# A change to a kernel

A Trainium2 kernel in Tile for eight cores. Each change is traced through the code before it is run; then its result is given, and at the end why.

## The inputs

From the reference program:

~~~python
kernel_name = 'mk_macaron_d1_jaxref_r8_d86179'
~~~

The reference program's inputs, by name, type and shape, before any split over the cores:

~~~text
L0_attn_x: bfloat16 [2, 1024, 128]
L0_attn_W_kv_down: bfloat16 [128, 128]
L0_attn_W_k_up: bfloat16 [128, 128]
L0_attn_W_v_up: bfloat16 [128, 128]
L0_attn_W_q: bfloat16 [128, 128]
L0_attn_W_q_rope: bfloat16 [128, 32]
L0_attn_W_k_rope: bfloat16 [128, 32]
L0_attn_W_o: bfloat16 [128, 128]
L0_ffn_gate_weight: bfloat16 [32, 128]
L0_ffn_gate_up_proj: bfloat16 [32, 192, 128]
L0_ffn_down_proj: bfloat16 [32, 128, 96]
~~~

## The kernel

This version passes the check below. Parts that the changes do not touch are left out, as marked.

~~~python
import numpy as np
import ml_dtypes
import concourse.bass as bass
from concourse import mybir
BF = mybir.dt.bfloat16
F = mybir.dt.float32
I32 = mybir.dt.int32
H = mybir.dt.float16
ACT = mybir.ActivationFunctionType
OP = mybir.AluOpType
AX = mybir.AxisListType
GROUPS = [list(range(8))]
P = 128
SCALE = 1.0 / float(np.sqrt(40.0))
BIG = -30000.0
SAFE = 60.0
EPS = 1e-5
def input_shard_spec():
    c = ("core_a", "core_b", "hbm")
    return {"L0_ffn_gate_up_proj": (c, None, None), "L0_ffn_down_proj": (c, None, None)}
def _tables():
    inv = 1.0 / 10000.0 ** (np.arange(0, 32, 2, dtype=np.float32) / 32)
# ... lines 23 to 26 left out
    il = np.arange(16)
# ... lines 28 to 55 left out
def ln(nc, wk, x, xn, epst, mhalf):
    st = wk.tile([P, 6], F, name="ln_st")
    mv = wk.tile([P, 2], F, name="ln_mv")
    rs = wk.tile([P, 1], F, name="ln_rs")
    nc.vector.bn_stats(out=st[:], in_=x)
    nc.vector.bn_aggr(out=mv[:], in_=st[:])
    nc.gpsimd.tensor_scalar(out=rs[:], in0=mv[:, 1:2], scalar1=EPS, scalar2=None, op0=OP.add)
    nc.gpsimd.tensor_tensor(out=rs[:], in0=rs[:], in1=mhalf, op=OP.pow)
    nc.vector.tensor_scalar(out=xn, in0=x, scalar1=mv[:, 0:1], scalar2=rs[:], op0=OP.subtract, op1=OP.mult)
def load(tc, s, ins, cp):
    nc = tc.nc
    pcf_h, pcb_h, cb_h = [nc.inline_tensor(a, name=n) for a, n in zip(_tables(), ("t_pcf", "t_pcb", "t_cb"))]
    s.xb = cp.tile([P, 2, P], BF, name="xb")
    s.cb = cp.tile([P, 276], BF, name="cb")
    s.pcf = cp.tile([P, 264], F, name="pcf")
    s.pcb = cp.tile([P, P], BF, name="pcb")
    s.gw = cp.tile([32, P], BF, name="gw")
    s.wg = cp.tile([P, 2, 3, P], BF, name="wg")
    s.dn = cp.tile([P, 4, 96], BF, name="dn")
    s.wd = cp.tile([P, P], BF, name="wd")
    s.up = cp.tile([P, 288], BF, name="up")
    s.wq = cp.tile([P, P], BF, name="wq")
    s.wqr = cp.tile([P, 32], BF, name="wqr")
    s.wop = cp.tile([P, 4, P], BF, name="wop")
    gu = ins["L0_ffn_gate_up_proj"]
    for g, eng in enumerate((nc.scalar, nc.sync)):
        eng.dma_start(out=s.wg[:, g, :, :], in_=gu[:, g * 96:(g + 1) * 96, :].rearrange("e (kj s) d -> e kj s d", s=3))
    pid = nc.sync.partition_id()
    nc.sync.dma_start(out=s.xb[:], in_=ins["L0_attn_x"].rearrange("b (i c) d -> i b c d", c=8)[:, :, bass.ds(pid, 1), :])
    s.warm = cp.tile([P, 1], F, name="warm")
    s.cf = cp.tile([P, P], F, name="cf")
    nc.vector.memset(s.warm[:], 0.0)
    nc.scalar.activation(out=s.warm[:], in_=s.warm[:], func=ACT.Silu)
# ... lines 89 to 99 left out
    s.mhalf = cp.tile([P, 1], F, name="mhalf")
# ... lines 101 to 103 left out
    s.idt = cp.tile([P, P], BF, name="idt")
    nc.vector.tensor_copy(out=s.idt[:], in_=s.cf[:])
    s.one = cp.tile([P, P], BF, name="one")
    nc.vector.memset(s.one[:], 1.0)
    nc.vector.memset(s.wop[:].rearrange("p a b -> p (a b)").bitcast(F), 0.0)
    s.idb = s.idt[:]
    s.onesb = s.one[:]
    s.ub = s.cb[:, 0:128]
# ... lines 112 to 114 left out
def load_late(tc, ins, s):
    wo = ins["L0_attn_W_o"].rearrange("(g h r) d -> h r g d", h=4, r=8)
    for h in range(4):
        tc.nc.sync.dma_start(out=s.wop[h * 32:h * 32 + 8, :, :], in_=wo[h])
def bcast(tc, dst, src, pat, view=None, stream=None):
    with tc.collective(replica_groups=GROUPS, shared_outs=[dst], sems=1, stream=stream) as cc:
        (recv,) = cc.sems
        n = cc.remote_dma_broadcast_einops(dst if view is None else view, src, remote_sem=recv, repeat=pat)
        cc.wait_inc(recv, n, acquire=[dst])
def route_local(nc, s, wk, ps, xnt32, mask, em, rec):
    pl = ps.tile([P, 32], F, tag="misc", name="pl")
    nc.tensor.matmul(pl[:], lhsT=xnt32, rhs=s.gt[:], start=True, stop=True)
    lg = wk.tile([P, 32], F, name="lg")
    m8 = wk.tile([P, 8], F, name="m8")
    rep = wk.tile([P, 32], F, name="rep")
    sm = wk.tile([P, 1], F, name="sm")
# ... lines 131 to 134 left out
    nm = wk.tile([P, 1], F, name="nm")
    th = wk.tile([P, 32], F, name="th")
    td = wk.tile([P, 32], F, name="td")
# ... lines 138 to 145 left out
def route_global(nc, s, wk, ps, mall, b, em, wexp):
    pp = ps.tile([P, 32], F, tag="misc", name="pp")
    seq = [(s.lm[:, r, :], mall(r, b)) for r in range(8)]
    if b:
        seq += [(s.onesb, mall(r, 0)) for r in range(8)]
    for k, (a, m) in enumerate(seq):
        nc.tensor.matmul(pp[:], lhsT=a, rhs=m, start=(k == 0), stop=(k == len(seq) - 1))
    wkx = wk.tile([P, 32, 4], H, name="wkx")
    nc.vector.scalar_tensor_tensor(out=wkx[:], in0=pp[:, :, None].to_broadcast([P, 32, 4]), scalar=127.5, in1=em[:, :, None].to_broadcast([P, 32, 4]), op0=OP.is_lt, op1=OP.mult)
    pe = ps.tile([P, P], F, tag="misc", name="pe")
    nc.tensor.matmul(pe[:], lhsT=wkx[:].rearrange("p e k -> p (e k)"), rhs=s.idb, start=True, stop=True)
    nc.scalar.copy(out=wexp, in_=pe[:])
def chunk_w(s, gu, j):
    return s.wt[:].rearrange("p r f -> p (r f)")[:, bass.ds(gu * 24 + j, P, step=48)]
def general(tc, s, outs):
    nc = tc.nc
    with tc.sbuf_pool(name="g_c", bufs=1) as gp, tc.sbuf_pool(name="g_w", bufs=2) as wk, tc.psum_pool(name="g_ps", bufs=2) as ps:
        xt = gp.tile([P, 2, P], F, name="g_x")
        nc.vector.tensor_copy(out=xt[:], in_=s.xb[:])
        def lnt(b, xnt, xnt32=None):
            xn = wk.tile([P, P], F, name="g_xn")
            ln(nc, wk, xt[:, b, :], xn[:], None, s.mhalf[:])
            pt = ps.tile([P, P], F, tag="misc", name="g_pt")
            nc.tensor.transpose(pt[:], xn[:], s.cf[:])
            nc.scalar.copy(out=xnt, in_=pt[:])
            if xnt32 is not None:
                nc.vector.tensor_copy(out=xnt32, in_=pt[:])
        def moe():
            mask = gp.tile([P, 2, 32], BF, name="g_mask")
            mall = gp.tile([P, 8, 2, 32], BF, name="g_mall")
            em = gp.tile([P, 2, 32], F, name="g_em")
            rec = gp.tile([P, 2], F, name="g_rec")
            xnt = gp.tile([P, 2, P], H, name="g_xnt")
            for b in range(2):
                x32 = wk.tile([P, P], F, name="g_x32")
# ... lines 181 to 183 left out
            for b in range(2):
                wexp = wk.tile([P, P], H, name="g_wexp")
                route_global(nc, s, wk, ps, lambda r, bb: mall[:, r, bb, :], b, em[:, b, :], wexp[:])
                hw = wk.tile([P, 24, P], BF, name="g_hw")
                for j in range(24):
                    pgu = ps.tile([P, 2, P], F, tag="misc", name="g_pgu")
                    for gu in range(2):
                        nc.tensor.matmul(pgu[:, gu, :], lhsT=chunk_w(s, gu, j), rhs=xnt[:, b, :], start=True, stop=True)
                    sg = wk.tile([P, P], BF, name="g_sg")
                    h = wk.tile([P, P], BF, name="g_h")
# ... lines 194 to 196 left out
                po = ps.tile([P, P], F, tag="misc", name="g_po")
# ... lines 198 to 200 left out
        def attn():
            iv = gp.tile([P, 8, P], F, name="g_iv")
            cv = gp.tile([P, 1], F, name="g_cv")
# ... lines 204 to 206 left out
            kl = gp.tile([P, 2, 2, P], H, name="g_kl")
            ql = gp.tile([P, 2, 2, P], H, name="g_ql")
            vl = gp.tile([P, 2, P], H, name="g_vl")
            ka = gp.tile([P, 8, 2, 2, P], H, name="g_ka")
            va = gp.tile([P, 8, 2, P], H, name="g_va")
            for b in range(2):
                xnt = wk.tile([P, P], H, name="g_xa")
                lnt(b, xnt[:])
                for base, dst in ((0, kl), (3, ql)):
                    pk = ps.tile([P, 3, P], F, tag="misc", name="g_pk")
                    for a in range(3):
                        nc.tensor.matmul(pk[:, a, :], lhsT=s.wkq[:, base + a, :], rhs=xnt[:], start=(a == 0), stop=(a == 2), skip_group_check=True)
                    ms = wk.tile([P, P], F, name="g_ms")
                    nk = wk.tile([P, 2, P], F, name="g_nk")
# ... lines 221 to 223 left out
                pv = ps.tile([P, P], F, tag="misc", name="g_pv")
# ... lines 225 to 228 left out
            for b in range(2):
                at = wk.tile([P, 16, 32], BF, name="g_at")
                nc.vector.memset(at[:], 0.0)
                for h in range(16):
                    g, h4 = h // 4, h % 4
                    a, r0 = g // 2, (g % 2) * 64
                    qh = wk.tile([P, P], H, name="g_qh")
                    nc.vector.tensor_mul(qh[r0:r0 + 64], ql[r0:r0 + 64, b, a, :], s.mq[r0:r0 + 64, h4:h4 + 1].to_broadcast([64, P]))
                    sc = wk.tile([P, 8, P], F, name="g_sc")
                    for c4 in range(2):
                        pq = ps.tile([P, 4, P], F, tag="misc", name="g_pq")
                        nc.tensor.matmul(pq[:], lhsT=qh[r0:r0 + 64], rhs=ka[r0:r0 + 64, c4 * 4:c4 * 4 + 4, b, a, :], start=True, stop=True)
                        nc.vector.tensor_add(sc[:, c4 * 4:c4 * 4 + 4, :], pq[:], iv[:, c4 * 4:c4 * 4 + 4, :])
                    mx = wk.tile([P, 1], F, name="g_mx")
                    nc.vector.tensor_reduce(out=mx[:], in_=sc[:], axis=AX.XY, op=OP.max)
                    nc.vector.tensor_scalar(out=mx[:], in0=mx[:], scalar1=-1.0, scalar2=None, op0=OP.mult)
                    w = wk.tile([P, 8, P], BF, name="g_w")
                    sm = wk.tile([P, 1], F, name="g_sm")
                    nc.scalar.activation(out=w[:], in_=sc[:], func=ACT.Exp, scale=1.0, bias=mx[:], accum_out=sm[:])
                    pw = ps.tile([P, 8, P], BF, tag="misc", name="g_pw")
                    for c in range(8):
                        nc.tensor.transpose(pw[:, c, :], w[:, c, :], s.idb)
                    wt = wk.tile([P, 8, P], BF, name="g_wt")
                    nc.vector.tensor_copy(out=wt[:], in_=pw[:])
                    po = ps.tile([P, 8], F, tag="misc", name="g_pav")
# ... lines 254 to 257 left out
                pa = ps.tile([P, 4, P], BF, tag="misc", name="g_pa")
                for g in range(4):
                    nc.tensor.transpose(pa[:, g, :], at[:, 4 * g:4 * g + 4, :].rearrange("p a b -> p (a b)"), s.idb)
                att = wk.tile([P, 4, P], BF, name="g_att")
                nc.vector.tensor_copy(out=att[:], in_=pa[:])
                po2 = ps.tile([P, P], F, tag="misc", name="g_po2")
# ... lines 264 to 269 left out
        for b in range(2):
            fb = wk.tile([P, P], BF, name="g_fb")
            fa = gp.tile([P, 8, P], BF, name=f"g_fa{b}")
            nc.vector.tensor_copy(out=fb[:], in_=xt[:, b, :])
            bcast(tc, fa[:], fb[:], "R p d -> S p R d")
            nc.sync.dma_start(out=outs[0][b].rearrange("(i c) d -> i c d", c=8), in_=fa[:])
def route_local(nc, s, wk, ps, xnt32, mask, em, rec):
    softmax, fin = route_mask(nc, s, wk, ps, xnt32, mask)
    softmax()
    fin(em, rec)
def route_mask(nc, s, wk, ps, xnt32, mask):
    pl = ps.tile([P, 32], F, tag="misc", name="pl")
    nc.tensor.matmul(pl[:], lhsT=xnt32, rhs=s.gt[:], start=True, stop=True)
    m8 = wk.tile([P, 8], F, name="m8")
    lg = wk.tile([P, 32], F, name="lg")
    rep = wk.tile([P, 32], F, name="rep")
    nc.vector.max(out=m8[:], in_=pl[:])
    nc.vector.tensor_copy(out=lg[:], in_=pl[:])
    nc.vector.match_replace(out=rep[:], in_to_replace=m8[:], in_values=lg[:], imm_value=-3.0e38)
    nc.vector.tensor_tensor(out=mask, in0=rep[:], in1=lg[:], op=OP.not_equal)
    nm = wk.tile([P, 1], F, name="nm")
    th = wk.tile([P, 32], F, name="th")
    nc.vector.tensor_scalar(out=nm[:], in0=m8[:, 0:1], scalar1=-0.5, scalar2=None, op0=OP.mult)
    def softmax():
        nc.scalar.activation(out=th[:], in_=lg[:], func=ACT.Tanh, scale=0.5, bias=nm[:])
    def fin(em, rec):
        td = wk.tile([P, 32], F, name="td")
        sm = wk.tile([P, 1], F, name="sm")
        nc.vector.tensor_scalar(out=td[:], in0=th[:], scalar1=-1.0, scalar2=1.0, op0=OP.mult, op1=OP.add)
        nc.vector.reciprocal(out=td[:], in_=td[:])
        nc.vector.scalar_tensor_tensor(out=td[:], in0=th[:], scalar=1.0, in1=td[:], op0=OP.add, op1=OP.mult)
        nc.vector.scalar_tensor_tensor(out=em, in0=td[:], scalar=1.0, in1=mask, op0=OP.mult, op1=OP.mult, accum_out=sm[:])
        nc.vector.reciprocal(out=rec, in_=sm[:])
    return softmax, fin
def route_select(nc, s, wk, mall, b):
    ms = wk.tile([P, 8, 32], BF, name="msel")
    nc.vector.tensor_mul(ms[:], mall(slice(0, 8), b), s.ltx[:])
    return ms
def route_count(nc, s, wk, ps, mall, b, em, ms):
    pp = ps.tile([P, 32], F, tag="misc", name="pp")
    seq = [(s.ub, mall(r, b)) for r in range(8)]
    if b:
        seq += [(s.onesb, mall(r, 0)) for r in range(8)]
    seq += [(s.idb, ms[:, r, :]) for r in range(8)]
    for k, (a, m) in enumerate(seq):
        nc.tensor.matmul(pp[:], lhsT=a, rhs=m, start=(k == 0), stop=(k == len(seq) - 1))
    wkx = wk.tile([P, 32, 4], H, name="wkx")
    nc.vector.scalar_tensor_tensor(out=wkx[:], in0=pp[:, :, None].to_broadcast([P, 32, 4]), scalar=127.5, in1=em[:, :, None].to_broadcast([P, 32, 4]), op0=OP.is_lt, op1=OP.mult)
    return wkx
def route_expand(nc, s, ps, wkx, wexp):
    pe = ps.tile([P, P], F, tag="misc", name="pe")
    nc.tensor.matmul(pe[:], lhsT=wkx[:].rearrange("p e k -> p (e k)"), rhs=s.idb, start=True, stop=True)
    nc.scalar.copy(out=wexp, in_=pe[:])
def route_global(nc, s, wk, ps, mall, b, em, wexp):
    wkx = route_count(nc, s, wk, ps, mall, b, em, route_select(nc, s, wk, mall, b))
    route_expand(nc, s, ps, wkx, wexp)
def chunk_w(s, gu, j):
    return s.wt[j // 8][:].rearrange("p r f -> p (r f)")[:, bass.ds(gu * 8 + j % 8, P, step=16)]
def chunk_d(s, j):
    return s.dt[:, (j % 8) * 3 + j // 8, :]
def rope_k(nc, wk, cs, n, m, out):
    ms = wk.tile([P, P], H, name="ms")
    nk = wk.tile([P, 2, P], H, name="nk")
    nc.vector.tensor_mul(ms[:], m, cs[:, 1, :])
    nc.vector.tensor_mul(nk[:], n, cs[:, 0:1, :].to_broadcast([P, 2, P]))
    for a in range(2):
        nc.vector.tensor_add(out(a), nk[:, a, :].rearrange("p (kb il) -> p kb il", il=16), ms[:].rearrange("p (kb il) -> p kb il", il=16))
def rope_q(nc, wk, cs, n, m, out):
    mq = wk.tile([P, P], H, name="mq")
    nq = wk.tile([P, 2, P], H, name="nq")
    nc.vector.tensor_mul(mq[:], m, cs[:, 1, :])
    nc.vector.tensor_mul(nq[:], n, cs[:, 0:1, :].to_broadcast([P, 2, P]))
    nc.vector.tensor_add(out, nq[:], mq[:, None, :].to_broadcast([P, 2, P]))
class Attention:
    def __init__(self, nc, tc, s, cp, wk, ps, cc, b, sems):
        self.nc, self.tc, self.s, self.wk, self.ps, self.cc, self.b = nc, tc, s, wk, ps, cc, b
        self.kl = cp.tile([P, 2, P], H, name=f"kl{b}")
        self.vl = cp.tile([P, P], H, name=f"vl{b}")
        self.ql = cp.tile([P, 2, P], H, name=f"ql{b}")
        self.qblk = cp.tile([P, 2, 4, P], H, name=f"qblk{b}")
        self.kall = [cp.tile([P, 8, P], H, name=f"kall{b}{a}") for a in range(2)]
        self.vall = cp.tile([P, 8, P], H, name=f"vall{b}")
        self.vaug = cp.tile([P, 8, 16, 32], H, name=f"vaug{b}")
        self.st = cp.tile([P, 4], F, name=f"st{b}")
        self.ns = 3 if b else 1
        self.sall = cp.tile([P, 8, self.ns], F, name=f"sall{b}")
        self.smx = cp.tile([P, self.ns], F, name=f"smx{b}")
        self.sct = cp.tile([P, 1], F, name=f"sct{b}")
        self.sems = sems
        self.tiles = []
# ... lines 360 to 363 left out
        self.av = None
        self.live = {}
    def dsts(self):
        return [t[:] for t in (*self.kall, self.vall, self.sall)]
    def kview(self, a):
        return self.kl[:, a, :].rearrange("p (il kb) -> p kb il", kb=8)
    def send_k(self, a):
        gather(self.cc, self.sems[a], self.kall[a][:], self.kl[:, a, :], "R p f -> S p R f")
    def send_v(self):
        gather(self.cc, self.sems[2], self.vall[:], self.vl[:].rearrange_multi_partition("(kb il) d -> kb il d", il=16), "R kb il d -> S R il kb d",
               view=self.vall[:].rearrange_multi_partition("(r il) kb d -> r il kb d", il=16))
    def norms(self, k, eng):
        nc = self.nc
        src = (self.kl, self.ql)[k]
        sq = self.wk.tile([P, 2, P], BF, name="sq")
        eng.tensor_mul(sq[:], src[:], src[:])
        pn = self.ps.tile([P, 2, P], F, tag="misc", name="pn")
        nc.tensor.matmul(pn[:], lhsT=self.s.onesb, rhs=sq[:], start=True, stop=True)
        return pn
    def largest(self, k, pn):
        k = self.ns if k else 0
        self.nc.vector.tensor_reduce(out=self.st[:, k:k + 1], in_=pn[:], axis=AX.XY, op=OP.max)
    def send_stats(self):
        gather(self.cc, self.sems[3], self.sall[:], self.st[:, 0:self.ns], "R p f -> S p R f")
    def spread_q(self):
        for a in range(2):
            self.nc.vector.tensor_mul(self.qblk[:, a].rearrange("p h (x t) -> p h x t", t=32), self.ql[:, a, :].rearrange("p (x t) -> p x t", t=32)[:, None].to_broadcast([P, 4, 4, 32]),
                                      self.s.mqx.rearrange("p (h t) -> p h t", t=32)[:, :, None, :].to_broadcast([P, 4, 4, 32]))
    def bound(self):
        nc = self.nc
        nc.vector.tensor_reduce(out=self.smx[:], in_=self.sall[:].rearrange("p r f -> p f r"), axis=AX.X, op=OP.max)
        nc.vector.tensor_scalar(out=self.sct[:], in0=self.smx[:, 0:1], scalar1=self.st[:, self.ns:self.ns + 1], scalar2=SAFE * SAFE, op0=OP.mult, op1=OP.is_le)
    def fill_v(self):
        for half in range(2):
            self.nc.gpsimd.tensor_copy(out=self.vaug[:, 4 * half:4 * half + 4, :, 0:8], in_=self.vall[:, 4 * half:4 * half + 4, :].rearrange("p k (h r) -> p k h r", r=8))
    def scores(self, n):
        nc, s = self.nc, self.s
        sc = self.ps.tile([P, 2, 512], F, tag="sc", name="sc", bufs=2)
        wt = self.wk.tile([P, 2, 512], BF, name="wt", bufs=3)
        lay, off = [], 0
        for kb, a in self.tiles[n]:
            nq = P - 16 * kb
            lay.append((kb, a, off, nq))
            off += 4 * nq
        for k, (kb, a, off, nq) in enumerate(lay):
            for gp in range(2):
                r = slice(64 * gp, 64 * gp + 64)
                o = sc[:, gp, off:off + 4 * nq].rearrange("p (h q) -> p h q", h=4)
                nc.tensor.matmul(o, lhsT=self.kall[a][:].rearrange("p r f -> p (r f)")[r, bass.ds(kb, P, step=8)], rhs=self.qblk[r, a, :, 16 * kb:P], start=(k == 0), stop=False, skip_group_check=True, tile_position=(64 * gp, 0))
        for k, (kb, a, off, nq) in enumerate(lay):
            for gp in range(2):
                r = slice(64 * gp, 64 * gp + 64)
                o = sc[:, gp, off:off + 4 * nq].rearrange("p (h q) -> p h q", h=4)
                nc.tensor.matmul(o[:, :, 0:16], lhsT=s.pcb[r, :], rhs=s.mrhs[r, None, :].to_broadcast([64, 4, 16]), start=False, stop=(k == len(lay) - 1), skip_group_check=True, tile_position=(64 * gp, 0))
        nc.scalar.activation(out=wt[:], in_=sc[:], func=ACT.Exp, scale=self.sct[:])
        self.live[n] = (wt, lay)
    def values(self, n):
        nc = self.nc
        wt, lay = self.live.pop(n)
        if self.av is None:
            self.av = self.ps.tile([P, 4, P], F, tag="av", name=f"av{self.b}", bufs=2)
        for k, (kb, a, off, nq) in enumerate(lay):
            for gp in range(2):
                g = 2 * a + gp
                for h in range(4):
                    nc.tensor.matmul(self.av[32 * h:32 * h + 32, g, 16 * kb:P], lhsT=self.vaug[:, kb, 4 * g + h, :], rhs=wt[:, gp, off + h * nq:off + (h + 1) * nq],
                                     start=(n == 0 and k == 0 and gp == 0), stop=(n == len(self.tiles) - 1 and k == len(lay) - 1 and gp == 1), skip_group_check=True, tile_position=(0, 32 * h))
    def finish(self, xin, xout):
        for _ in self.finish_steps(xin, xout):
            pass
    def finish_steps(self, xin, xout):
        nc, s, wk = self.nc, self.s, self.wk
        t1 = wk.tile([P, 16, 32], F, name="t1")
        nc.vector.transpose(out=t1[:].rearrange("p a b -> p (a b)"), in_=self.av[:].rearrange("p a b -> p (a b)"))
        yield
        rc = wk.tile([P, 16], F, name="rc")
        nc.vector.reciprocal(out=rc[:], in_=t1[:, :, 8])
        nc.vector.tensor_mul(s.apad[:, :, 0:8], t1[:, :, 0:8], rc[:, :, None].to_broadcast([P, 16, 8]))
        yield
        at = wk.tile([P, 512], H, name="at")
        nc.vector.transpose(out=at[:], in_=s.apad[:].rearrange("p a b -> p (a b)"))
        yield
        po = self.ps.tile([P, P], F, tag="misc", name="pwo")
        for g in range(4):
            nc.tensor.matmul(po[:], lhsT=at[:, g * P:(g + 1) * P], rhs=s.wop[:, g, :], start=(g == 0), stop=(g == 3))
        nc.vector.tensor_add(xout, po[:], xin)
        yield
class Moe:
    def __init__(self, nc, s, cp, wk, ps, tag):
        self.nc, self.s, self.wk, self.ps = nc, s, wk, ps
        self.h = cp.tile([P, 24, P], H, name="h" + tag)
        self.hw = cp.tile([P, 24, P], H, name="hw" + tag)
        self.wexp = cp.tile([P, P], H, name="wexp" + tag)
        self.em = cp.tile([P, 32], F, name="em" + tag)
        self.rec = cp.tile([P, 1], F, name="rec" + tag)
        self.pend = {}
    def hidden(self, q, xnt, act=False):
        nc = self.nc
        pg = self.ps.tile([P, 2, 4, P], F, tag="sc", name="sc_gu", bufs=2)
        for gu in range(2):
            for j in range(4):
                nc.tensor.matmul(pg[:, gu, j, :], lhsT=chunk_w(self.s, gu, 4 * q + j), rhs=xnt, start=(j == 0), stop=(j == 3), skip_group_check=True)
        if act:
            sg = self.wk.tile([P, 4, P], H, name="sgh")
            uu = self.wk.tile([P, 4, P], H, name="uuh")
            nc.scalar.activation(out=sg[:], in_=pg[:, 0], func=ACT.Silu)
            nc.scalar.copy(out=uu[:], in_=pg[:, 1])
            self.pend[q] = (uu[:], sg[:])
        else:
            sg = self.wk.tile([P, 4, P], F, name="sg")
            nc.scalar.activation(out=sg[:], in_=pg[:, 0], func=ACT.Silu)
            self.pend[q] = (pg[:, 1], sg[:])
    def mul(self, q):
        u, sg = self.pend.pop(q)
        self.nc.vector.tensor_mul(self.h[:, 4 * q:4 * q + 4, :], u, sg)
    def weigh(self, q, pool=False):
        (self.nc.gpsimd if pool else self.nc.vector).tensor_mul(self.hw[:, 4 * q:4 * q + 4, :], self.h[:, 4 * q:4 * q + 4, :], self.wexp[:, None, :].to_broadcast([P, 4, P]))
    def down(self, q):
        if q == 0:
            self.po = self.ps.tile([P, P], F, tag="misc", name="po")
        for j in range(4 * q, 4 * q + 4):
            self.nc.tensor.matmul(self.po[:], lhsT=self.hw[:, j, :], rhs=chunk_d(self.s, j), start=(j == 0), stop=(j == 23))
    def add(self, xin, xout):
        self.nc.vector.scalar_tensor_tensor(out=xout, in0=self.po[:], scalar=self.rec[:], in1=xin, op0=OP.mult, op1=OP.add)
def gather(cc, sem, dst, src, pat, view=None):
    n = cc.remote_dma_broadcast_einops(dst if view is None else view, src, remote_sem=sem, repeat=pat)
    cc.wait_inc(sem, n, acquire=[dst])
def fast(tc, s, ins, outs, cp, wk, ps):
    nc = tc.nc
    s.apad = cp.tile([P, 16, 32], H, name="apad")
    x1 = cp.tile([P, P], F, name="x1")
    x2 = cp.tile([P, P], F, name="x2")
    fb = [cp.tile([P, P], BF, name=f"fb{b}") for b in range(2)]
    fa = [cp.tile([P, 8, P], BF, name=f"fa{b}") for b in range(2)]
    s.wt = [cp.tile([P, 8, 256], BF, name=f"wt{k}") for k in range(3)]
    wtl = cp.tile([P, 3, 16, 2, 8], BF, name="wtl")
    s.dt = cp.tile([P, 24, P], BF, name="dt")
    dtp = cp.tile([P, 3, P], BF, name="dtp")
    s.gt = cp.tile([P, 32], F, name="gt")
    s.ltx = cp.tile([P, 8, 32], BF, name="ltx")
    s.wkq = cp.tile([P, 6, P], H, name="wkq")
    s.wv = cp.tile([P, P], H, name="wv")
    mask = [cp.tile([P, 32 + k], BF, name=f"mask{k}") for k in range(2)]
    mall = [cp.tile([P, 8, 32 + k], BF, name=f"mall{k}") for k in range(2)]
    m1, m3 = (Moe(nc, s, cp, wk, ps, k) for k in "13")
    at = {}
    ones = float(np.array([0x3C003C00], np.uint32).view(np.float32)[0])
    def stats(x, tag):
        st = wk.tile([P, 6], F, name="ln_st")
        mv = cp.tile([P, 2], F, name="mv_" + tag)
        nc.vector.bn_stats(out=st[:], in_=x)
        nc.vector.bn_aggr(out=mv[:], in_=st[:])
        return mv
    def rstd(mv, tag):
        rs = cp.tile([P, 1], F, name="rs_" + tag)
        nc.gpsimd.tensor_scalar(out=rs[:], in0=mv[:, 1:2], scalar1=EPS, scalar2=None, op0=OP.add)
        nc.gpsimd.tensor_tensor(out=rs[:], in0=rs[:], in1=s.mhalf[:], op=OP.pow)
        return rs
    def norm(x, mv, rs):
        xn = wk.tile([P, P], F, name="xn")
        nc.vector.tensor_scalar(out=xn[:], in0=x, scalar1=mv[:, 0:1], scalar2=rs[:], op0=OP.subtract, op1=OP.mult)
        return xn
    def flip(xn):
        pt = ps.tile([P, P], F, tag="misc", name="ptx")
        nc.tensor.transpose(pt[:], xn[:], s.cf[:])
        return pt
    def f16(pt, tag, copy):
        xnt = cp.tile([P, P], H, name="xnt_" + tag)
        copy(out=xnt[:], in_=pt[:])
        return xnt
    def f32(pt, tag):
        x32 = cp.tile([P, P], F, name="x32_" + tag)
        nc.vector.tensor_copy(out=x32[:], in_=pt[:])
        return x32
    def emit(b, sem):
        gather(cc, sem, fa[b][:], fb[b][:], "R p d -> S p R d")
        nc.sync.dma_start(out=outs[0][b].rearrange("(i c) d -> i c d", c=8), in_=fa[b][:])
    a1 = Attention(nc, tc, s, cp, wk, ps, None, 1, None)
    a0 = Attention(nc, tc, s, cp, wk, ps, None, 0, None)
    shared = [t[:] for t in (*s.wt, s.dt, *mall, *fa)] + a1.dsts() + a0.dsts()
    dtl = nc.dram_tensor("down_t", [P, 3, P], BF)
    with tc.collective(replica_groups=GROUPS, shared_outs=shared, sems=16) as cc, tc.manual_schedule():
        S = list(cc.sems)
        a1.cc = a0.cc = cc
        a1.sems, a0.sems = S[8:12], S[12:16]
# ... lines 549 to 553 left out
        def wflip(k, copy):
            pw = ps.tile([P, 2, 16, 8], BF, tag="misc", name="pw")
            for g in range(2):
                nc.tensor.transpose(pw[:, g, :, :].rearrange("p a b -> p (a b)"), s.wg[:, g, k, :], s.idb)
            copy(out=wtl[:, k].rearrange("p e g j -> p g e j"), in_=pw[:])
            gather(cc, S[k], s.wt[k][:], wtl[:, k].rearrange("p e g j -> p (e g j)"), "R p f -> S p R f")
        dw = ps.tile([P, 4, P], F, tag="av", name="dw", bufs=2)
        def keep_warm(n):
            for k in range(n):
                nc.tensor.matmul(dw[:, 0, :], lhsT=s.idb, rhs=s.idb, start=True, stop=True)
        keep_warm(11)
        wflip(0, nc.vector.tensor_copy)
        mva = stats(s.xb[:, 0, :], "a")
        rsa = rstd(mva, "a")
        keep_warm(2)
# ... lines 569 to 571 left out
        pg = ps.tile([P, 32], BF, tag="misc", name="pg")
        nc.tensor.transpose(pg[:], s.gw[:], s.idb[0:32, 0:32])
        nc.scalar.copy(out=s.gt[:], in_=pg[:])
        keep_warm(8)
        mvc = stats(s.xb[:, 1, :], "c")
        rsc = rstd(mvc, "c")
        dnv = s.dn[:].rearrange("p e f -> p (e f)")
        pd = ps.tile([P, 3, P], BF, tag="misc", name="pd")
        for k in range(3):
            nc.tensor.transpose(pd[:, k, :], dnv[:, bass.ds(k, P, step=3)], s.idb)
        nc.scalar.mul(out=dtp[:], in_=pd[:], mul=0.5)
        keep_warm(8)
        xa = norm(s.xb[:, 0, :], mva, rsa)
        pt = flip(xa)
        xnta = f16(pt, "a", nc.scalar.copy)
        x32a = f32(flip(xa), "a")
        wdt = cp.tile([P, P], BF, name="wdt")
        pw = ps.tile([P, P], BF, tag="misc", name="pwd")
        nc.tensor.transpose(pw[:], s.wd[:], s.idb)
        nc.scalar.copy(out=wdt[:], in_=pw[:])
        keep_warm(6)
        xc = norm(s.xb[:, 1, :], mvc, rsc)
        nc.sync.dma_start(out=dtl[:, :, :], in_=dtp[:])
        load_late(tc, ins, s)
        nc.gpsimd.tensor_copy(out=s.ltx[:], in_=s.pcf[:, 256:264, None].to_broadcast([P, 8, 32]))
        cs = s.pcf[:, 0:256].rearrange("p (k t) -> p k t", k=2)
        cs16 = cp.tile([P, 2, P], H, name="cs16")
# ... lines 599 to 601 left out
        gather(cc, S[4], mall[0][:], mask[0][:], "R p e -> S p R e")
        m1.hidden(0, xnta[:])
        nc.gpsimd.tensor_scalar(out=kv[:, 3:5, :, 0:32], in0=s.wq[:].rearrange("p (a c r) -> p a c r", a=2, c=2), scalar1=SCALE, scalar2=None, op0=OP.mult)
        for a in range(2):
# ... lines 606 to 609 left out
        m1.mul(0)
        m1.hidden(1, xnta[:])
        fin1(m1.em[:], m1.rec[:])
        pc = flip(xc)
        xntc = f16(pc, "c", nc.scalar.copy)
        pf = ps.tile([P, 288], F, tag="misc", name="pf")
        nc.tensor.matmul(pf[:], lhsT=wdt[:], rhs=s.up[:], start=True, stop=True)
        m1.mul(1)
        nc.scalar.copy(out=kv[:, 0:2, :, 0:32], in_=pf[:, 0:128].rearrange("p (a c r) -> p a c r", a=2, c=2))
        nc.scalar.copy(out=kv[:, 0:2, :, 32:64], in_=pf[:, None, None, 256:288].to_broadcast([P, 2, 2, 32]))
        nc.scalar.mul(out=kv[:, 2, :, 32:48], in_=pf[:, None, 272:288].to_broadcast([P, 2, 16]), mul=-1.0)
        nc.scalar.copy(out=kv[:, 2, :, 48:64], in_=pf[:, None, 256:272].to_broadcast([P, 2, 16]))
        nc.scalar.copy(out=s.wv[:], in_=pf[:, 128:256])
        def keys(xnt):
            pk = ps.tile([P, 3, P], F, tag="misc", name="pk")
            for a in range(3):
                nc.tensor.matmul(pk[:, a, :], lhsT=s.wkq[:, a, :], rhs=xnt, start=(a == 0), stop=(a == 2), skip_group_check=True)
            pv = ps.tile([P, P], F, tag="av", name="pv", bufs=2)
            nc.tensor.matmul(pv[:], lhsT=xnt, rhs=s.wv[:], start=True, stop=True)
            return pk, pv
        def queries(xnt):
            pq = ps.tile([P, 3, P], F, tag="misc", name="pq")
            for a in range(3):
                nc.tensor.matmul(pq[:, a, :], lhsT=s.wkq[:, 3 + a, :], rhs=xnt, start=(a == 0), stop=(a == 2), skip_group_check=True)
            return pq
        m1.hidden(2, xnta[:], act=True)
        pk, pv = keys(xntc[:])
        pk16 = cp.tile([P, 3, P], H, name="pk16")
        nc.scalar.copy(out=pk16[:], in_=pk[:])
        m1.mul(2)
        sel = route_select(nc, s, wk, lambda r, _: mall[0][:, r, :], 0)
        m1.hidden(3, xnta[:])
        nc.scalar.copy(out=a1.vl[:], in_=pv[:])
        wkx = route_count(nc, s, wk, ps, lambda r, _: mall[0][:, r, :], 0, m1.em[:], sel)
        rope_k(nc, wk, cs16, pk16[:, 0:2, :], pk16[:, 2, :], a1.kview)
        gather(cc, S[3], s.dt[:], dtl[:, :, :].rearrange("(q j) k d -> q (j k) d", j=8), "R q a d -> S R q a d", view=s.dt[:].rearrange_multi_partition("(r q) a d -> r q a d", q=16))
        a1.send_k(0)
        a1.send_k(1)
        a1.send_v()
        m1.mul(3)
        m1.hidden(4, xnta[:], act=True)
        route_expand(nc, s, ps, wkx, m1.wexp[:])
        pq = queries(xntc[:])
        pq16 = cp.tile([P, 3, P], H, name="pq16")
        m1.weigh(0)
        m1.weigh(1, pool=True)
        m1.mul(4)
        m1.hidden(5, xnta[:])
        nc.scalar.copy(out=pq16[:], in_=pq[:])
        nc.scalar.activation(out=s.warm[:], in_=s.warm[:], func=ACT.Exp)
        m1.weigh(2)
        m1.weigh(3, pool=True)
        m1.weigh(4)
        m1.mul(5)
        m1.weigh(5)
        for q in range(6):
            m1.down(q)
        nc.vector.tensor_reduce(out=a1.st[:, 1:3], in_=wtl[:].rearrange("p s e g j -> p g (s e) j"), axis=AX.XY, op=OP.max, apply_absolute_value=True)
        pn = a1.norms(0, nc.gpsimd)
        a1.largest(0, pn)
        a1.send_stats()
        rope_q(nc, wk, cs16, pq16[:, 0:2, :], pq16[:, 2, :], a1.ql[:])
        pn = a1.norms(1, nc.gpsimd)
        m1.add(s.xb[:, 0, :], x1[:])
        mvd = stats(x1[:], "d")
        rsd = rstd(mvd, "d")
        a1.fill_v()
        nc.gpsimd.memset(a0.vaug[:].rearrange("p a b c -> p (a b c)").bitcast(F), ones)
        a1.spread_q()
        xd = norm(x1[:], mvd, rsd)
        a1.largest(1, pn)
        a1.bound()
        a1.scores(0)
        a1.scores(1)
        pt = flip(xd)
        xntd = f16(pt, "d", nc.vector.tensor_copy)
        a1.values(0)
        pk, pv = keys(xntd[:])
        pq = queries(xntd[:])
        a1.scores(2)
        rope_k(nc, wk, cs, pk[:, 0:2, :], pk[:, 2, :], a0.kview)
        a0.send_k(0)
        a0.send_k(1)
        pn = a0.norms(0, nc.vector)
        rope_q(nc, wk, cs, pq[:, 0:2, :], pq[:, 2, :], a0.ql[:])
        a0.largest(0, pn)
        a0.send_stats()
        nc.vector.tensor_copy(out=a0.vl[:], in_=pv[:])
        a0.send_v()
        a1.values(1)
        a1.scores(3)
        pn = a0.norms(1, nc.gpsimd)
        a0.spread_q()
        a0.largest(1, pn)
        a0.bound()
        a0.fill_v()
        a1.values(2)
        a1.scores(4)
        a1.values(3)
        a1.scores(5)
        a1.values(4)
        a1.scores(6)
        a1.values(5)
        a0.scores(0)
        a1.values(6)
        a0.scores(1)
        mn = cp.tile([P, 4], F, name="mn")
        fine0 = cp.tile([P, 1], F, name="fine0")
        fine = cp.tile([P, 1], I32, name="fine")
        wsq = cp.tile([P, 2], F, name="wsq")
        ones32 = cp.tile([P, P], F, name="ones32")
        def filled(k):
            pc = ps.tile([P, 32], F, tag="misc", name="pc")
            for r in range(8):
                nc.tensor.matmul(pc[:], lhsT=s.onesb, rhs=mall[k][:, r, 0:32], start=(r == 0), stop=(r == 7))
            nc.vector.tensor_reduce(out=mn[:, k:k + 1], in_=pc[:], axis=AX.X, op=OP.min)
        nc.gpsimd.memset(ones32[:], 1.0)
        for n in range(9):
# ... lines 728 to 730 left out
            else:
                a1.scores(n)
# ... lines 733 to 735 left out
            if n == 5:
                pw2 = ps.tile([P, 2], F, tag="misc", name="pw2")
# ... lines 738 to 740 left out
                nc.vector.scalar_tensor_tensor(out=fine0[:], in0=mn[:, 0:1], scalar=127.5, in1=mn[:, 3:4], op0=OP.is_ge, op1=OP.mult)
                nc.vector.tensor_mul(mask[1][:, 32:33], a0.sct[:], a1.sct[:])
        nc.scalar.activation(out=s.warm[:], in_=s.warm[:], func=ACT.Silu)
        a0.finish(x1[:], x2[:])
        a1.values(7)
        a1.values(8)
        mve = stats(x2[:], "e")
        rse = rstd(mve, "e")
        fins = a1.finish_steps(s.xb[:, 1, :], fb[1][:])
        next(fins)
        xe = norm(x2[:], mve, rse)
        pt = flip(xe)
        xnte = f16(pt, "e", nc.scalar.copy)
        next(fins)
        x32e = f32(flip(xe), "e")
        next(fins)
        mall3 = lambda r, _: mall[1][:, r, 0:32]
        smax3, fin3 = route_mask(nc, s, wk, ps, x32e[:], mask[1][:, 0:32])
        gather(cc, S[5], mall[1][:], mask[1][:], "R p e -> S p R e")
        m3.hidden(0, xnte[:])
        smax3()
        m3.mul(0)
        m3.hidden(1, xnte[:], act=True)
        fin3(m3.em[:], m3.rec[:])
        m3.hidden(2, xnte[:])
        sel = route_select(nc, s, wk, mall3, 0)
        m3.mul(1)
        wkx = route_count(nc, s, wk, ps, mall3, 0, m3.em[:], sel)
        next(fins)
        emit(1, S[7])
        m3.mul(2)
        m3.hidden(3, xnte[:], act=True)
        route_expand(nc, s, ps, wkx, m3.wexp[:])
        m3.weigh(1, pool=True)
        m3.weigh(0)
        m3.mul(3)
        m3.hidden(4, xnte[:], act=True)
        m3.weigh(2)
        m3.down(0)
        m3.weigh(3)
        m3.hidden(5, xnte[:])
        m3.down(1)
        m3.down(2)
        m3.mul(4)
        m3.weigh(4)
        m3.down(3)
        filled(1)
        nc.vector.tensor_reduce(out=mn[:, 2:3], in_=mall[1][:, :, 32:33], axis=AX.XY, op=OP.min)
        m3.mul(5)
        m3.weigh(5)
        m3.down(4)
        m3.down(5)
        nc.vector.tensor_mul(mn[:, 2:3], mn[:, 2:3], fine0[:])
        nc.vector.tensor_scalar(out=fine[:], in0=mn[:, 1:2], scalar1=127.5, scalar2=mn[:, 2:3], op0=OP.is_ge, op1=OP.mult)
        m3.add(x2[:], fb[0][:])
        emit(0, S[6])
    return fine
def kernel(tc, ins, outs):
    nc = tc.nc
    with tc.sbuf_pool(name="cp", bufs=1) as cp:
        with tc.sbuf_pool(name="wk", bufs=2) as wk, tc.psum_pool(name="ps", bufs=2) as ps:
            s = S()
            fine = fast(tc, s, ins, outs, cp, wk, ps)
        flag = nc.values_load(fine[0:1, 0:1], min_val=0, max_val=1)
        with tc.If(flag < 1):
            general(tc, s, outs)
~~~

## The check

Each version is built for the chip and then run in the instruction-level simulator with its race detector on. The run must end, and the outputs must be finite and agree with the reference within bounds. A version can fail by a data race, a semaphore race, a deadlock, NaN or inf, wrong values, a read of memory that it has not written, or a refusal by the build. The simulator fills memory that was never written with NaN and refuses most reads of bytes that still belong to an earlier tile. Tile gives a tile its slot at its first write; tiles of one tag take their slots in the order in which the code first writes them, while other ready work may be reordered; a deadlock over slots is found when the kernel is built.

## Change 1, to the kernel above

~~~diff
--- before.py
+++ after.py
@@ -78,13 +78,15 @@
     s.wqr = cp.tile([P, 32], BF, name="wqr")
     s.wop = cp.tile([P, 4, P], BF, name="wop")
     gu = ins["L0_ffn_gate_up_proj"]
-    for g, eng in enumerate((nc.scalar, nc.sync)):
-        eng.dma_start(out=s.wg[:, g, :, :], in_=gu[:, g * 96:(g + 1) * 96, :].rearrange("e (kj s) d -> e kj s d", s=3))
+    for g in range(2):
+        nc.scalar.dma_start(out=s.wg[:, g, :, :], in_=gu[:, g * 96:(g + 1) * 96, :].rearrange("e (kj s) d -> e kj s d", s=3))
     pid = nc.sync.partition_id()
     nc.sync.dma_start(out=s.xb[:], in_=ins["L0_attn_x"].rearrange("b (i c) d -> i b c d", c=8)[:, :, bass.ds(pid, 1), :])
     s.warm = cp.tile([P, 1], F, name="warm")
     s.cf = cp.tile([P, P], F, name="cf")
     nc.vector.memset(s.warm[:], 0.0)
+    s.one = cp.tile([P, P], BF, name="one")
+    nc.vector.memset(s.one[:], 1.0)
     nc.scalar.activation(out=s.warm[:], in_=s.warm[:], func=ACT.Silu)
     nc.scalar.dma_start(out=s.gw[:], in_=ins["L0_ffn_gate_weight"][:, :])
     nc.scalar.dma_start(out=s.dn[:], in_=ins["L0_ffn_down_proj"].rearrange("e d f -> d e f"))
@@ -103,8 +105,6 @@
     nc.gpsimd.affine_select(out=s.cf[:], in_=s.cf[:], pattern=[[-1, P]], base=0, channel_multiplier=1, compare_op=OP.is_equal, fill=0.0)
     s.idt = cp.tile([P, P], BF, name="idt")
     nc.vector.tensor_copy(out=s.idt[:], in_=s.cf[:])
-    s.one = cp.tile([P, P], BF, name="one")
-    nc.vector.memset(s.one[:], 1.0)
     nc.vector.memset(s.wop[:].rearrange("p a b -> p (a b)").bitcast(F), 0.0)
     s.idb = s.idt[:]
     s.onesb = s.one[:]
@@ -327,13 +327,14 @@
     return s.wt[j // 8][:].rearrange("p r f -> p (r f)")[:, bass.ds(gu * 8 + j % 8, P, step=16)]
 def chunk_d(s, j):
     return s.dt[:, (j % 8) * 3 + j // 8, :]
-def rope_k(nc, wk, cs, n, m, out):
+def rope_k(nc, wk, cs, n, m, out, eng=None):
     ms = wk.tile([P, P], H, name="ms")
     nk = wk.tile([P, 2, P], H, name="nk")
-    nc.vector.tensor_mul(ms[:], m, cs[:, 1, :])
-    nc.vector.tensor_mul(nk[:], n, cs[:, 0:1, :].to_broadcast([P, 2, P]))
+    eng = eng or nc.vector
+    eng.tensor_mul(ms[:], m, cs[:, 1, :])
+    eng.tensor_mul(nk[:], n, cs[:, 0:1, :].to_broadcast([P, 2, P]))
     for a in range(2):
-        nc.vector.tensor_add(out(a), nk[:, a, :].rearrange("p (kb il) -> p kb il", il=16), ms[:].rearrange("p (kb il) -> p kb il", il=16))
+        eng.tensor_add(out(a), nk[:, a, :].rearrange("p (kb il) -> p kb il", il=16), ms[:].rearrange("p (kb il) -> p kb il", il=16))
 def rope_q(nc, wk, cs, n, m, out):
     mq = wk.tile([P, P], H, name="mq")
     nq = wk.tile([P, 2, P], H, name="nq")
@@ -457,6 +458,7 @@
         self.em = cp.tile([P, 32], F, name="em" + tag)
         self.rec = cp.tile([P, 1], F, name="rec" + tag)
         self.pend = {}
+        self.done = 0
     def hidden(self, q, xnt, act=False):
         nc = self.nc
         pg = self.ps.tile([P, 2, 4, P], F, tag="sc", name="sc_gu", bufs=2)
@@ -479,10 +481,11 @@
     def weigh(self, q, pool=False):
         (self.nc.gpsimd if pool else self.nc.vector).tensor_mul(self.hw[:, 4 * q:4 * q + 4, :], self.h[:, 4 * q:4 * q + 4, :], self.wexp[:, None, :].to_broadcast([P, 4, P]))
     def down(self, q):
-        if q == 0:
+        if self.done == 0:
             self.po = self.ps.tile([P, P], F, tag="misc", name="po")
         for j in range(4 * q, 4 * q + 4):
-            self.nc.tensor.matmul(self.po[:], lhsT=self.hw[:, j, :], rhs=chunk_d(self.s, j), start=(j == 0), stop=(j == 23))
+            self.nc.tensor.matmul(self.po[:], lhsT=self.hw[:, j, :], rhs=chunk_d(self.s, j), start=(self.done == 0), stop=(self.done == 23))
+            self.done += 1
     def add(self, xin, xout):
         self.nc.vector.scalar_tensor_tensor(out=xout, in0=self.po[:], scalar=self.rec[:], in1=xin, op0=OP.mult, op1=OP.add)
 def gather(cc, sem, dst, src, pat, view=None):
@@ -560,8 +563,8 @@
         dw = ps.tile([P, 4, P], F, tag="av", name="dw", bufs=2)
         def keep_warm(n):
             for k in range(n):
-                nc.tensor.matmul(dw[:, 0, :], lhsT=s.idb, rhs=s.idb, start=True, stop=True)
-        keep_warm(11)
+                nc.tensor.matmul(dw[:, 0, :], lhsT=s.onesb, rhs=s.onesb, start=True, stop=True)
+        keep_warm(24)
         wflip(0, nc.vector.tensor_copy)
         mva = stats(s.xb[:, 0, :], "a")
         rsa = rstd(mva, "a")
@@ -575,21 +578,16 @@
         keep_warm(8)
         mvc = stats(s.xb[:, 1, :], "c")
         rsc = rstd(mvc, "c")
+        xa = norm(s.xb[:, 0, :], mva, rsa)
+        pt = flip(xa)
+        xnta = f16(pt, "a", nc.scalar.copy)
+        x32a = f32(flip(xa), "a")
         dnv = s.dn[:].rearrange("p e f -> p (e f)")
         pd = ps.tile([P, 3, P], BF, tag="misc", name="pd")
         for k in range(3):
             nc.tensor.transpose(pd[:, k, :], dnv[:, bass.ds(k, P, step=3)], s.idb)
         nc.scalar.mul(out=dtp[:], in_=pd[:], mul=0.5)
-        keep_warm(8)
-        xa = norm(s.xb[:, 0, :], mva, rsa)
-        pt = flip(xa)
-        xnta = f16(pt, "a", nc.scalar.copy)
-        x32a = f32(flip(xa), "a")
-        wdt = cp.tile([P, P], BF, name="wdt")
-        pw = ps.tile([P, P], BF, tag="misc", name="pwd")
-        nc.tensor.transpose(pw[:], s.wd[:], s.idb)
-        nc.scalar.copy(out=wdt[:], in_=pw[:])
-        keep_warm(6)
+        keep_warm(4)
         xc = norm(s.xb[:, 1, :], mvc, rsc)
         nc.sync.dma_start(out=dtl[:, :, :], in_=dtp[:])
         load_late(tc, ins, s)
@@ -601,12 +599,16 @@
         smax1, fin1 = route_mask(nc, s, wk, ps, x32a[:], mask[0][:])
         gather(cc, S[4], mall[0][:], mask[0][:], "R p e -> S p R e")
         m1.hidden(0, xnta[:])
+        wdt = cp.tile([P, P], BF, name="wdt")
+        pw = ps.tile([P, P], BF, tag="misc", name="pwd")
+        nc.tensor.transpose(pw[:], s.wd[:], s.idb)
         nc.gpsimd.tensor_scalar(out=kv[:, 3:5, :, 0:32], in0=s.wq[:].rearrange("p (a c r) -> p a c r", a=2, c=2), scalar1=SCALE, scalar2=None, op0=OP.mult)
         for a in range(2):
             nc.gpsimd.tensor_scalar(out=kv[:, 3 + a, :, 32:64], in0=s.wqr[:, None, :].to_broadcast([P, 2, 32]), scalar1=SCALE, scalar2=None, op0=OP.mult)
         nc.gpsimd.tensor_scalar(out=kv[:, 5, :, 32:48], in0=s.wqr[:, None, 16:32].to_broadcast([P, 2, 16]), scalar1=-SCALE, scalar2=None, op0=OP.mult)
         nc.gpsimd.tensor_scalar(out=kv[:, 5, :, 48:64], in0=s.wqr[:, None, 0:16].to_broadcast([P, 2, 16]), scalar1=SCALE, scalar2=None, op0=OP.mult)
         smax1()
+        nc.scalar.copy(out=wdt[:], in_=pw[:])
         m1.mul(0)
         m1.hidden(1, xnta[:])
         fin1(m1.em[:], m1.rec[:])
@@ -632,64 +634,65 @@
             for a in range(3):
                 nc.tensor.matmul(pq[:, a, :], lhsT=s.wkq[:, 3 + a, :], rhs=xnt, start=(a == 0), stop=(a == 2), skip_group_check=True)
             return pq
+        mall1 = lambda r, _: mall[0][:, r, :]
         m1.hidden(2, xnta[:], act=True)
         pk, pv = keys(xntc[:])
         pk16 = cp.tile([P, 3, P], H, name="pk16")
         nc.scalar.copy(out=pk16[:], in_=pk[:])
+        sel = route_select(nc, s, wk, mall1, 0)
         m1.mul(2)
-        sel = route_select(nc, s, wk, lambda r, _: mall[0][:, r, :], 0)
         m1.hidden(3, xnta[:])
         nc.scalar.copy(out=a1.vl[:], in_=pv[:])
-        wkx = route_count(nc, s, wk, ps, lambda r, _: mall[0][:, r, :], 0, m1.em[:], sel)
-        rope_k(nc, wk, cs16, pk16[:, 0:2, :], pk16[:, 2, :], a1.kview)
+        wkx = route_count(nc, s, wk, ps, mall1, 0, m1.em[:], sel)
+        rope_k(nc, wk, cs16, pk16[:, 0:2, :], pk16[:, 2, :], a1.kview, nc.gpsimd)
         gather(cc, S[3], s.dt[:], dtl[:, :, :].rearrange("(q j) k d -> q (j k) d", j=8), "R q a d -> S R q a d", view=s.dt[:].rearrange_multi_partition("(r q) a d -> r q a d", q=16))
+        m1.mul(3)
+        route_expand(nc, s, ps, wkx, m1.wexp[:])
+        m1.hidden(4, xnta[:], act=True)
         a1.send_k(0)
         a1.send_k(1)
         a1.send_v()
-        m1.mul(3)
-        m1.hidden(4, xnta[:], act=True)
-        route_expand(nc, s, ps, wkx, m1.wexp[:])
         pq = queries(xntc[:])
         pq16 = cp.tile([P, 3, P], H, name="pq16")
+        m1.weigh(1, pool=True)
         m1.weigh(0)
-        m1.weigh(1, pool=True)
         m1.mul(4)
         m1.hidden(5, xnta[:])
         nc.scalar.copy(out=pq16[:], in_=pq[:])
         nc.scalar.activation(out=s.warm[:], in_=s.warm[:], func=ACT.Exp)
         m1.weigh(2)
         m1.weigh(3, pool=True)
+        m1.mul(5)
         m1.weigh(4)
-        m1.mul(5)
         m1.weigh(5)
-        for q in range(6):
+        for q in (0, 2, 1, 4, 3, 5):
             m1.down(q)
-        nc.vector.tensor_reduce(out=a1.st[:, 1:3], in_=wtl[:].rearrange("p s e g j -> p g (s e) j"), axis=AX.XY, op=OP.max, apply_absolute_value=True)
-        pn = a1.norms(0, nc.gpsimd)
-        a1.largest(0, pn)
-        a1.send_stats()
         rope_q(nc, wk, cs16, pq16[:, 0:2, :], pq16[:, 2, :], a1.ql[:])
-        pn = a1.norms(1, nc.gpsimd)
         m1.add(s.xb[:, 0, :], x1[:])
         mvd = stats(x1[:], "d")
         rsd = rstd(mvd, "d")
+        pn = a1.norms(0, nc.vector)
+        pnq = a1.norms(1, nc.vector)
+        xd = norm(x1[:], mvd, rsd)
+        nc.vector.tensor_reduce(out=a1.st[:, 1:3], in_=wtl[:].rearrange("p s e g j -> p g (s e) j"), axis=AX.XY, op=OP.max, apply_absolute_value=True)
         a1.fill_v()
         nc.gpsimd.memset(a0.vaug[:].rearrange("p a b c -> p (a b c)").bitcast(F), ones)
+        a1.largest(0, pn)
+        a1.send_stats()
+        pt = flip(xd)
+        a1.largest(1, pnq)
+        xntd = f16(pt, "d", nc.vector.tensor_copy)
         a1.spread_q()
-        xd = norm(x1[:], mvd, rsd)
-        a1.largest(1, pn)
         a1.bound()
         a1.scores(0)
         a1.scores(1)
-        pt = flip(xd)
-        xntd = f16(pt, "d", nc.vector.tensor_copy)
-        a1.values(0)
         pk, pv = keys(xntd[:])
         pq = queries(xntd[:])
-        a1.scores(2)
         rope_k(nc, wk, cs, pk[:, 0:2, :], pk[:, 2, :], a0.kview)
         a0.send_k(0)
         a0.send_k(1)
+        a1.values(0)
+        a1.scores(2)
         pn = a0.norms(0, nc.vector)
         rope_q(nc, wk, cs, pq[:, 0:2, :], pq[:, 2, :], a0.ql[:])
         a0.largest(0, pn)
@@ -698,7 +701,7 @@
         a0.send_v()
         a1.values(1)
         a1.scores(3)
-        pn = a0.norms(1, nc.gpsimd)
+        pn = a0.norms(1, nc.vector)
         a0.spread_q()
         a0.largest(1, pn)
         a0.bound()
@@ -706,12 +709,8 @@
         a1.values(2)
         a1.scores(4)
         a1.values(3)
-        a1.scores(5)
+        a0.scores(0)
         a1.values(4)
-        a1.scores(6)
-        a1.values(5)
-        a0.scores(0)
-        a1.values(6)
         a0.scores(1)
         mn = cp.tile([P, 4], F, name="mn")
         fine0 = cp.tile([P, 1], F, name="fine0")
@@ -729,7 +728,7 @@
             if n < 7:
                 a0.scores(n + 2)
             else:
-                a1.scores(n)
+                a1.scores(n - 2)
             if n == 3:
                 filled(0)
                 nc.vector.tensor_mul(wsq[:], a1.smx[:, 1:3], a1.smx[:, 1:3])
@@ -740,60 +739,64 @@
                 nc.vector.tensor_scalar(out=mn[:, 3:4], in0=wsq[:, 0:1], scalar1=wsq[:, 1:2], scalar2=(60000.0 / 128.0) ** 2, op0=OP.mult, op1=OP.is_le)
                 nc.vector.scalar_tensor_tensor(out=fine0[:], in0=mn[:, 0:1], scalar=127.5, in1=mn[:, 3:4], op0=OP.is_ge, op1=OP.mult)
                 nc.vector.tensor_mul(mask[1][:, 32:33], a0.sct[:], a1.sct[:])
+        a1.values(5)
+        a1.scores(7)
+        a1.values(6)
+        a1.scores(8)
         nc.scalar.activation(out=s.warm[:], in_=s.warm[:], func=ACT.Silu)
         a0.finish(x1[:], x2[:])
         a1.values(7)
         a1.values(8)
+        keep_warm(16)
         mve = stats(x2[:], "e")
         rse = rstd(mve, "e")
-        fins = a1.finish_steps(s.xb[:, 1, :], fb[1][:])
-        next(fins)
         xe = norm(x2[:], mve, rse)
         pt = flip(xe)
         xnte = f16(pt, "e", nc.scalar.copy)
-        next(fins)
         x32e = f32(flip(xe), "e")
-        next(fins)
+        fins = a1.finish_steps(s.xb[:, 1, :], fb[1][:])
         mall3 = lambda r, _: mall[1][:, r, 0:32]
+        m3.hidden(0, xnte[:])
         smax3, fin3 = route_mask(nc, s, wk, ps, x32e[:], mask[1][:, 0:32])
         gather(cc, S[5], mall[1][:], mask[1][:], "R p e -> S p R e")
-        m3.hidden(0, xnte[:])
+        m3.mul(0)
         smax3()
-        m3.mul(0)
         m3.hidden(1, xnte[:], act=True)
-        fin3(m3.em[:], m3.rec[:])
         m3.hidden(2, xnte[:])
         sel = route_select(nc, s, wk, mall3, 0)
+        fin3(m3.em[:], m3.rec[:])
         m3.mul(1)
         wkx = route_count(nc, s, wk, ps, mall3, 0, m3.em[:], sel)
-        next(fins)
-        emit(1, S[7])
+        route_expand(nc, s, ps, wkx, m3.wexp[:])
         m3.mul(2)
         m3.hidden(3, xnte[:], act=True)
-        route_expand(nc, s, ps, wkx, m3.wexp[:])
         m3.weigh(1, pool=True)
         m3.weigh(0)
+        m3.hidden(4, xnte[:], act=True)
         m3.mul(3)
-        m3.hidden(4, xnte[:], act=True)
         m3.weigh(2)
         m3.down(0)
         m3.weigh(3)
         m3.hidden(5, xnte[:])
+        m3.down(2)
         m3.down(1)
-        m3.down(2)
         m3.mul(4)
         m3.weigh(4)
         m3.down(3)
-        filled(1)
-        nc.vector.tensor_reduce(out=mn[:, 2:3], in_=mall[1][:, :, 32:33], axis=AX.XY, op=OP.min)
         m3.mul(5)
         m3.weigh(5)
         m3.down(4)
         m3.down(5)
+        filled(1)
+        nc.vector.tensor_reduce(out=mn[:, 2:3], in_=mall[1][:, :, 32:33], axis=AX.XY, op=OP.min)
+        next(fins)
+        m3.add(x2[:], fb[0][:])
+        emit(0, S[6])
         nc.vector.tensor_mul(mn[:, 2:3], mn[:, 2:3], fine0[:])
         nc.vector.tensor_scalar(out=fine[:], in0=mn[:, 1:2], scalar1=127.5, scalar2=mn[:, 2:3], op0=OP.is_ge, op1=OP.mult)
-        m3.add(x2[:], fb[0][:])
-        emit(0, S[6])
+        for _ in fins:
+            pass
+        emit(1, S[7])
     return fine
 def kernel(tc, ins, outs):
     nc = tc.nc
~~~

### Trace

1. Hunks, in order.
- `load`: both `s.wg` loads go on `nc.scalar`. `s.one` and its memset move up.
- `rope_k`: an optional engine.
- `Moe`: a `done` counter drives `start`/`stop`.
- `keep_warm`: operands become `s.onesb`, and 11 becomes 24.
- Start of `fast`: the norm and flips of `xa` go ahead of `pd`. `wdt` goes after `m1.hidden(0)`. Warm counts change.
- First Moe: `sel`, `route_expand`, `send_k` and the weighing are reordered. Down order is 0,2,1,4,3,5.
- Attention: `pn` and `pnq` are both live. `a1.values(0)` moves behind `keys(xntd[:])`. `a1.scores(5..8)` move later.
- Tail: a new `keep_warm(16)` after `a1.values(8)`, writing `dw` (PSUM tag "av"). `fins`, `filled(1)` and the emits are reordered.

2. Is `s.onesb` written before the earliest `keep_warm`? `nc.vector.memset(s.one[:], 1.0)` is in `load`, and `s.onesb = s.one[:]` remains there. The tile is [P, P] BF for both operands, giving a [128,128] fp32 output in `dw[:, 0, :]`. That is legal. The two `s.wg` loads have disjoint `g` destinations.

3. Does `rope_k` on GpSimd touch PSUM? The call passes `pk16[:, 0:2, :]`, `cs16` and `a1.kview`, all SBUF; the later `a0` call has no engine and reads `pk` on VectorE. The rule that GpSimd cannot access PSUM is kept. `norms` now uses `nc.vector` on SBUF inputs. Closed.

4. Does `done` mark the group properly? m1 runs q=0: done 0..3, start at 0; q=2: 4..7; q=1: 8..11; q=4: 12..15; q=3: 16..19; q=5: 20..23, stop at 23. m3 runs 0,2,1,3,4,5, also 24 matmuls. Each chunk has been weighed earlier: m3's `weigh(2)` precedes `down(2)` and `weigh(1)` precedes `down(1)`. The sum holds.

5. Do the score tiles keep their pairs? Before the loop: a1 scores 0..4, values 0..4, and a0 scores 0,1. In the loop, n=0..6 issue `a0.scores(2..8)`; n=7 and 8 issue `a1.scores(5)` and `(6)`. Then values(5), scores(7), values(6), scores(8), values(7), values(8). Each `live` entry is made before its pop, with at most two waiting before a third, and `wt` has 3 buffers. The a0 values call lies among the loop lines left out.

6. Tag "misc", two slots. `pw` for `wdt` follows `pl`; `lg` and `m8` free `pl`, and the scalar copy frees `pw`. After `po`, `pn` and `pnq` fill both slots once `m1.add` has read `po`; `flip(xd)` then needs `largest(0, pn)`, which stands earlier on VectorE. In the tail `po` holds one slot, while `pc` and then `pwo` take the other in turn. No cycle shows here.

7. Tag "sc". m1's `hidden(3)` has `mul(3)` ahead of `hidden(4)`; `hidden(5)` is followed by `mul(5)` before the next score tile. In m3, `mul(0)` precedes `hidden(2)`, and `mul(2)` stands before `hidden(3)`, with `act=True` tiles freed by ScalarE. These slots turn over.

8. Tag "av", `bufs=2`. The tiles are first written in this order: `dw`, `pv` for xntc, `pv` for xntd, `av1` in `a1.values(0)`, then `av0` in a0's first values. Formerly the last use of `dw` was `keep_warm(6)`, before any `pv`, so both slots were available to the rest. Now `keep_warm(16)` writes `dw` after `a1.values(8)`. A release depends on all accessors of a tile, so `dw` occupies one slot until that late point. One slot is left for `pv`, `pv`, `av1`, `av0`.

9. First trip over the single slot. `pv` (xntc) is freed by `nc.scalar.copy(out=a1.vl[:], in_=pv[:])`. `pv` (xntd) takes it in `keys`, and is freed by `nc.vector.tensor_copy(out=a0.vl[:], in_=pv[:])`. In code order TensorE then has `a1.values(0)`, which needs that slot, followed by `scores(2)` and the matmul in `a0.norms(0, nc.vector)`. VectorE has `a0.largest(0, pn)` ahead of the `a0.vl` copy. So `values(0)` waits for the copy, the copy stands behind `largest`, and `largest` waits for a matmul behind `values(0)`. In code order this is a cycle. If ready work is reordered, the copy can go ahead of `largest` and break it.

10. Second trip. `av1` then holds the only slot from `a1.values(0)` until `next(fins)`, where `nc.vector.transpose` reads `self.av` at the end of the tail. `av0` must be written while `av1` is live: a0's output must be complete before `a0.finish(x1[:], x2[:])`, and x2 feeds everything up to m3. `av1` cannot be freed first in code order, since its values(5) to values(8) come after or around a0's. Hence `av0` needs the slot of `dw`, whose last accessor is `keep_warm(16)`, placed after `a0.finish` in the code. `a0.finish` needs `av0`. In code order this is another cycle: `av0` on `dw`'s release, release on `keep_warm(16)`, and that behind `av0`'s matmuls in the TensorE stream.

11. Could reordering escape step 10? The sixteen matmuls read only `s.onesb` and write `dw`, so they have no data dependence on `a0.finish` and could be hoisted if the scheduler were free to do so. But the region is opened with `tc.manual_schedule()`, whose name points to kept code order, and dummy matmuls placed between real ones only serve if the order is kept. Its exact freedom is not printed. The skill's PSUM page gives eight 2 KiB banks: "sc" takes 2×2, "av" 2, "misc" 2, all eight, so no spare bank exists to relieve the tag.

12. Remaining places. The tail's first `next(fins)` comes after `a1.values(8)` and the rest runs after `m3.add`, with `s.apad` already consumed by a0's finish in VectorE order. `fb[1]` is written before `emit(1, S[7])`. `mn[:, 1:2]` and `mn[:, 2:3]` are written before `fine`. S[6] and S[7] keep their separate uses. The gathers keep their semaphores. Nothing fails here.

13. Weighing. Arithmetic, engine legality, indices and the other two tags hold. The fault is the lifetime of `dw`: one extended tile in a two-slot tag needing `av1` and `av0` together. In code order the build meets the cycle of step 9 first, and that of step 10 cannot be avoided without hoisting `keep_warm(16)`. The forecast is a slot deadlock found at build, with the remaining doubt on how freely the scheduler may reorder.

Verdict before the run: it deadlocks (chance of passing: 21 in 100).

### Result

The version deadlocked.

~~~text
concourse.bass_interp.DeadlockException: Deadlock detected!
Tile av1_589 (needed by I-590, InstMatmult from kernel.py::430) is waiting for a slot of tag 'av' of pool 'ps' (bufs=2); all of that tag's slots are held by dw_208, pv_573.
If the tiles on a line above must be live at the same time, raise bufs= for their tag or give some of them another tag.
Core 0, ins I-591, InstMatmult from kernel.py::430 deadlocked waiting for instruction I-590, InstMatmult from kernel.py::430 to start in instruction I-591
Core 0, ins I-592, InstMatmult from kernel.py::430 deadlocked waiting for instruction I-591, InstMatmult from kernel.py::430 to start in instruction I-592
Core 0, ins I-594, InstMatmult from kernel.py::430 deadlocked waiting for instruction I-592, InstMatmult from kernels/tile_own_6
~~~

## Trying a fix

Steps 8 and 9 found it: av1_589, needed by I-590 in a1.values(0), finds both 'av' slots held by dw_208, kept alive by keep_warm(16), and pv_573, the xntd tile. Step 10's av0 cycle would follow. A fresh tile for the late warming releases dw after keep_warm(4).

~~~diff
--- before.py
+++ after.py
@@ -748,4 +748,5 @@
         a1.values(7)
         a1.values(8)
+        dw = ps.tile([P, 4, P], F, tag="av", name="dw2", bufs=2)
         keep_warm(16)
         mve = stats(x2[:], "e")
~~~

keep_warm reads dw when called, so its sixteen late matmuls write dw2. The first dw is free before the second pv, av1 takes the slot of the copied first pv, and av0 follows the second pv. dw2 then waits only for the transpose of av0 in a0.finish, which needs nothing behind it on TensorE. PSUM stays at eight banks. The remaining risk is a second fault in the reordered tail or behind a left-out line. Chance of passing: 87 in 100.

The patched version passed the check.

The run confirms that a second 'av' tile for the late call clears the stop and that no later fault appears in the check; it was not run on a chip. The patch cures the fault and gives up no line of the change. `dw2` waits for the transpose of `av0`, which the output matmuls of `a0.finish` ahead of it already need. The run does not show which slot each tile took.

## Why change 1 failed

The deciding rule is Tile's, as step 8 uses it: a slot returns only after a tile's last accessor, and any later call through the same handle postpones that.

In the starting kernel `keep_warm(6)`, ahead of every `pv`, was the last printed use of `dw`. `a1.values(0)` also stood before `keys(xntd[:])`, so `av1` was first written before the second `pv`.

On a chip. The build stops while the instructions are being ordered, so no program exists and nothing reaches a chip.

The trace in hindsight. Steps 8 and 9 decided it. Step 9's doubt, that the copy might be moved ahead of `largest`, is settled by the stop, and step 11's reading of `manual_schedule()` agrees with it; what freedom the scheduler has elsewhere was not tested. Step 10's second cycle, `av0` against the late `dw`, was not reached, and it rests in part on the left-out loop lines that likely write `av0`. The patched version lacks it, since its late matmuls write `dw2`, first written after `av0` has been read.

To carry over. When a change gives a pool tile a later use, recompute its life to that new last accessor, then walk every later tile of its tag through the slots left. Check whether what frees the held slot stands, on its engine, behind work that waits for the new tile.
